# A change to a kernel

A Trainium2 kernel in Tile for eight cores. Each change is traced through the code before it is run; then its result is given, and at the end why.

## The inputs

From the reference program:

~~~python
kernel_name = 'mk_seq_preln_d1_jaxref_r4_ef8656'
~~~

The reference program's inputs, by name, type and shape, before any split over the cores:

~~~text
L0_attn_hidden_states: bfloat16 [1, 2048, 512]
L0_attn_in_proj_w: bfloat16 [512, 2576]
L0_attn_conv_w: bfloat16 [1536, 4]
L0_attn_conv_b: bfloat16 [1536]
L0_attn_dt_bias: bfloat16 [16]
L0_attn_A_log: bfloat16 [16]
L0_attn_D: bfloat16 [16]
L0_attn_norm_w: bfloat16 [1024]
L0_attn_out_proj_w: bfloat16 [1024, 512]
L0_attn_ln1_w: bfloat16 [512]
L0_attn_ln2_w: bfloat16 [512]
L0_attn_gate_w: bfloat16 [512, 2048]
L0_attn_up_w: bfloat16 [512, 2048]
L0_attn_down_w: bfloat16 [2048, 512]
L0_ffn_Wr: bfloat16 [512, 8]
L0_ffn_Wg: bfloat16 [8, 512, 352]
L0_ffn_Wu: bfloat16 [8, 512, 352]
L0_ffn_Wd: bfloat16 [8, 352, 512]
~~~

## The kernel

This version passes the check below.

~~~python
from contextlib import ExitStack
import numpy as np
import ml_dtypes
import concourse.bass as bass
import concourse.tile as tile
from concourse import mybir
from concourse.kernels.custom_comms.operand import DstId, remote_transfer
from concourse.libnrt import (
    PhysicalAddress,
    get_dma_mask_from_physical,
    logical_to_physical_core_id,
)
BF = mybir.dt.bfloat16
F32 = mybir.dt.float32
U32 = mybir.dt.uint32
AF = mybir.ActivationFunctionType
OP = mybir.AluOpType
AX = mybir.AxisListType
P = 128
NCORE = 8
GROUPS = [list(range(8))]
T = 256
D = 512
H = 16
EPS = 1e-5
NSLOT = 64
A = "L0_attn_"
def input_shard_spec():
    return {}
def bc(ap, axis, n):
    ap = ap.unsqueeze(axis)
    shape = list(ap.shape)
    shape[axis] = n
    return ap.to_broadcast(shape)
def to_first(arm):
    rank = arm.logical % NCORE
    def route(r):
        src = logical_to_physical_core_id(arm.logical - rank + r, arm.node_id_4, trn_type="TRN2")
        dst = logical_to_physical_core_id(arm.logical - rank, arm.node_id_4, trn_type="TRN2")
        return dst, get_dma_mask_from_physical(src, dst)
    dst, mask = route(rank)
    total = sum(bin(route(r)[1]).count("1") for r in range(NCORE))
    return rank, dst, mask, total
def kernel(tc, ins, outs):
    nc = tc.nc
    out = outs[0]
    bf16 = ml_dtypes.bfloat16
    ident_np = np.eye(P).astype(bf16)
    tri_np = np.triu(np.ones((P, P), np.float32))
    mneg_np = np.where(np.tril(np.ones((P, P)), -1) > 0, -1e30, 0.0).astype(bf16)
    swap_np = np.roll(np.eye(P), 64, axis=1).astype(bf16)
    sel48_np = np.zeros((P, H), np.float32)
    selc_np = np.zeros((48, 8, 2, 64), np.float32)
    for h in range(H):
        for s in range(3):
            sel48_np[s * H + h, h] = 1.0
            selc_np[s * H + h, h // 2, h % 2, :] = 1.0
    selc_np = selc_np.reshape(48, 1024).astype(bf16)
    const_np = np.concatenate(
        [ident_np, tri_np.view(bf16), mneg_np, swap_np, sel48_np.astype(bf16)], axis=1)
    NC_ = const_np.shape[1]
    const2_np = np.concatenate(
        [np.triu(np.ones((P, P))).astype(bf16),
         np.tile(np.arange(1, 129, dtype=np.float32), (P, 1)).view(bf16)], axis=1)
    core_np = np.zeros((NCORE, 24), np.float32)
    for r in range(NCORE):
        core_np[r, :r] = 1.0
        core_np[r, 8] = 1.0 if r > 0 else 0.0
        core_np[r, 16:24] = np.arange(8)
    const_d = nc.inline_tensor(const_np, name="c_const")
    selc_d = nc.inline_tensor(selc_np, name="c_selc")
    const2_d = nc.inline_tensor(const2_np, name="c_const2")
    core_d = nc.inline_tensor(core_np.astype(bf16), name="c_core")
    with (
        tc.tile_pool(name="wts", bufs=1) as wp,
        tc.tile_pool(name="const", bufs=1) as cp,
        tc.tile_pool(name="act", bufs=1) as ap_,
        tc.tile_pool(name="wk", bufs=2) as wk,
        tc.tile_pool(name="ps", bufs=8, space=bass.MemoryType.PSUM) as pp,
        ExitStack() as ordered,
    ):
        def bank(dt=F32):
            n = 512 if dt == F32 else 1024
            return pp.tile([P, n], dt, name="bank", tag="bank")
        ET = mybir.EngineType
        ordered.enter_context(tc.manual_schedule(engines={ET.PE, ET.DVE, ET.Activation, ET.Pool, ET.SP}))
        pid = nc.sync.partition_id()
        x = ins[A + "hidden_states"][0]
        xt = cp.tile([P, 2, D], BF, name="xt")
        xh = cp.tile([3, D], BF, name="xh")
        rows = cp.tile([1, 72], BF, name="rows")
        const = cp.tile([P, NC_], BF, name="const")
        vrow = cp.tile([16, P], BF, name="vrow")
        vrow2 = cp.tile([12, P], BF, name="vrow2")
        flag = cp.tile([3, 1], BF, name="flag")
        wrow = cp.tile([12, 512], BF, name="wrow")
        selc = cp.tile([48, 1024], BF, name="selc")
        ident = const[:, 0:128]
        tri = const[:, 128:384].bitcast(F32)
        mneg = const[:, 384:512]
        swap = const[:, 512:640]
        sel48 = const[0:48, 640:656]
        nc.scalar.dma_start(out=const[:], in_=const_d[:, :])
        nc.sync.dma_start(
            out=xt[:], in_=x[bass.ds(pid * T, T), :].rearrange("(c p) d -> p c d", p=P))
        nc.sync.dma_start(out=xh[:], in_=x[bass.ds(((pid + 7) % 8) * T + T - 3, 3), :])
        nc.gpsimd.dma_start(out=wrow[:], in_=ins[A + "conv_w"].rearrange("(t p) k -> t (p k)", p=P))
        nc.gpsimd.dma_start(out=vrow[0:4, :], in_=ins[A + "ln1_w"].rearrange("(k p) -> k p", p=P))
        nc.gpsimd.dma_start(out=vrow[4:16, :], in_=ins[A + "conv_b"].rearrange("(t p) -> t p", p=P))
        nc.scalar.dma_start(out=rows[:, 0:16], in_=ins[A + "dt_bias"][:].unsqueeze(0))
        nc.scalar.dma_start(out=rows[:, 16:32], in_=ins[A + "A_log"][:].unsqueeze(0))
        nc.gpsimd.dma_start(out=rows[:, 32:48], in_=ins[A + "D"][:].unsqueeze(0))
        pid_a = nc.scalar.partition_id()
        nc.scalar.dma_start(out=rows[:, 48:72], in_=core_d[bass.ds(pid_a, 1), :])
        nc.scalar.dma_start(out=flag[:], in_=core_d[bass.ds(pid_a, 1), 8:9].to_broadcast([3, 1]))
        win_d = ins[A + "in_proj_w"].rearrange("(k p) n -> p k n", p=P)
        w_in = wp.tile([P, 4, 1552], BF, name="w_in", tag="WA")
        w_z = wp.tile([P, 4, 1024], BF, name="w_z", tag="WB")
        for k in range(2):
            (nc.scalar if k else nc.sync).dma_start(out=w_in[:, 2 * k:2 * k + 2], in_=win_d[:, 2 * k:2 * k + 2, 1024:2576])
        nc.sync.dma_start(out=w_z[:], in_=win_d[:, :, 0:1024])
        nc.sync.dma_start(out=vrow2[0:4, :], in_=ins[A + "ln2_w"].rearrange("(k p) -> k p", p=P))
        nc.sync.dma_start(out=vrow2[4:12, :], in_=ins[A + "norm_w"].rearrange("(k p) -> k p", p=P))
        nc.sync.dma_start(out=selc[:], in_=selc_d[:, :])
        const2 = cp.tile([P, 384], BF, name="const2")
        nc.sync.dma_start(out=const2[:], in_=const2_d[:, :])
        trib = const2[:, 0:128]
        iota1 = const2[:, 128:384].bitcast(F32)
        wo = wp.tile([P, 8, D], BF, name="wo")
        nc.sync.dma_start(out=wo[:], in_=ins[A + "out_proj_w"].rearrange("(k p) n -> p k n", p=P))
        wgate = wp.tile([P, 4, 2048], BF, name="wgate", tag="WG")
        wup = wp.tile([P, 4, 2048], BF, name="wup", tag="WU")
        gd = ins[A + "gate_w"].rearrange("(k p) n -> p k n", p=P)
        ud = ins[A + "up_w"].rearrange("(k p) n -> p k n", p=P)
        def load_ffn(q):
            s = slice(q * 1024, (q + 1) * 1024)
            nc.sync.dma_start(out=wgate[:, :, s], in_=gd[:, :, s])
            nc.sync.dma_start(out=wup[:, :, s], in_=ud[:, :, s])
        load_ffn(0)
        wdown = wp.tile([P, 16, D], BF, name="wdown")
        wr = cp.tile([P, 4, 8], BF, name="wr")
        st = cp.tile([P, 3, 6], F32, name="st")
        mv = cp.tile([P, 3, 2], F32, name="mv")
        mhalf = cp.tile([P, 3], F32, name="mhalf")
        sc1 = cp.tile([P, 3, 3], F32, name="sc1")
        ones_r = cp.tile([1, P], BF, name="ones_r")
        ones_f = cp.tile([P, P], F32, name="ones_f")
        ones_b = cp.tile([P, 1], BF, name="ones_b")
        warm = cp.tile([P, 4], F32, name="warm")
        nc.gpsimd.memset(mhalf[:], -0.5)
        nc.gpsimd.memset(warm[:], 1.0)
        nc.gpsimd.tensor_tensor(out=warm[:, 1:2], in0=warm[:, 0:1], in1=mhalf[:, 0:1], op=OP.pow)
        nc.scalar.activation(out=warm[:, 2:3], in_=warm[:, 0:1], func=AF.Exp)
        nc.gpsimd.memset(ones_f[:], 1.0)
        nc.gpsimd.memset(ones_b[:], 1.0)
        nc.vector.memset(ones_r[:], 1.0)
        lm = cp.tile([P, 16, 8], F32, name="lm")
        nc.vector.memset(lm[:], 0.0)
        def stats(sl, src):
            nc.vector.bn_stats(out=st[sl], in_=src)
        wz = cp.tile([P, 512], BF, name="wz")
        nc.vector.memset(wz[:], 0.0)
        for c in range(2):
            nc.vector.bn_stats(out=st[:, c], in_=xt[:, c])
        for c in range(2):
            nc.vector.bn_aggr(out=mv[:, c], in_=st[:, c])
        nc.vector.tensor_scalar(out=sc1[:, 0:2, 0], in0=mv[:, 0:2, 1], scalar1=1.0 + EPS,
                                scalar2=EPS * EPS, op0=OP.mult, op1=OP.add)
        nc.gpsimd.tensor_tensor(out=sc1[:, 0:2, 0], in0=sc1[:, 0:2, 0], in1=mhalf[:, 0:2], op=OP.pow)
        wbank = bank()
        def warm_pe(n):
            for _ in range(n):
                nc.tensor.matmul(wbank[:], lhsT=wz[:, 0:P], rhs=wz[:], start=True, stop=True, skip_group_check=True)
        warm_pe(8)
        ptv_ = bank(BF)
        nc.tensor.transpose(out=ptv_[:, 0:16], in_=vrow[:], identity=ident[0:16, 0:16])
        for k in range(4):
            nc.tensor.transpose(out=ptv_[:, 16 + 12 * k:28 + 12 * k],
                                in_=wrow[:].rearrange("t (p k) -> t k p", k=4)[:, k], identity=ident[0:12, 0:12])
        vT = cp.tile([P, 64], F32, name="vT")
        nc.scalar.copy(out=vT[:], in_=ptv_[:, 0:64])
        ln1, cbf = vT[:, 0:4], vT[:, 4:16]
        cw = vT[:, 16:64].rearrange("p (k t) -> p k t", k=4)
        diag = ap_.tile([P, 12, 4, P], BF, name="diag", tag="bigA")
        for t in (0, 1):
            for k in range(4):
                nc.scalar.activation(out=diag[:, t, k], in_=ident, func=AF.Copy, scale=cw[:, k, t:t + 1])
        warm_pe(8)
        ht = cp.tile([P, 2, D], BF, name="ht")
        hh = cp.tile([3, D], BF, name="hh")
        xn = cp.tile([P, 2, D], F32, name="xn")
        hT = cp.tile([P, 4, 259], BF, name="hT")
        pts = [bank(BF) for c in range(3)]
        for c in range(2):
            nc.vector.tensor_scalar(out=ht[:, c], in0=xt[:, c], scalar1=mv[:, c, 0:1],
                                    scalar2=sc1[:, c, 0:1], op0=OP.subtract, op1=OP.mult)
            ptv = pts[c][:, 0:512].rearrange("p (k t) -> p k t", k=4)
            for k in range(4):
                nc.tensor.transpose(out=ptv[:, k, :], in_=ht[:, c, k * P:(k + 1) * P], identity=ident)
        prow = bank()
        nc.tensor.matmul(prow[:, 0:72], lhsT=ones_r[:], rhs=rows[:], start=True, stop=True)
        bcr = cp.tile([P, 72], F32, name="bcr")
        nc.scalar.copy(out=bcr[:], in_=prow[:, 0:72])
        dtb, alog, dsk = bcr[:, 0:16], bcr[:, 16:32], bcr[:, 32:48]
        coret, iota = bcr[:, 48:64], bcr[:, 64:72]
        ea = cp.tile([P, H], F32, name="ea")
        nc.scalar.activation(out=ea[:], in_=alog, func=AF.Exp)
        nc.vector.bn_stats(out=st[0:3, 2], in_=xh[:])
        nc.vector.bn_aggr(out=mv[0:3, 2], in_=st[0:3, 2])
        nc.vector.tensor_scalar(out=sc1[0:3, 2, 0:1], in0=mv[0:3, 2, 1:2], scalar1=1.0 + EPS,
                                scalar2=EPS * EPS, op0=OP.mult, op1=OP.add)
        nc.gpsimd.tensor_tensor(out=sc1[0:3, 2, 0:1], in0=sc1[0:3, 2, 0:1], in1=mhalf[0:3, 0:1], op=OP.pow)
        for c in range(2):
            nc.vector.tensor_tensor(out=hT[:, :, 3 + c * P:3 + (c + 1) * P],
                                    in0=pts[c][:, 0:512].rearrange("p (k t) -> p k t", k=4),
                                    in1=bc(ln1, 2, P), op=OP.mult)
        nc.vector.tensor_tensor(out=sc1[0:3, 2, 0:1], in0=sc1[0:3, 2, 0:1], in1=flag[:], op=OP.mult)
        nc.vector.tensor_scalar(out=hh[:], in0=xh[:], scalar1=mv[0:3, 2, 0:1],
                                scalar2=sc1[0:3, 2, 0:1], op0=OP.subtract, op1=OP.mult)
        pthv = pts[2][:, 0:16].rearrange("p (k t) -> p k t", k=4)
        def halo():
            for k in range(4):
                nc.tensor.transpose(out=pthv[:, k, 0:3], in_=hh[:, k * P:(k + 1) * P], identity=ident[0:3, 0:3])
            nc.vector.tensor_tensor(out=hT[:, :, 0:3], in0=pthv[:, :, 0:3], in1=bc(ln1, 2, 3), op=OP.mult)
        recv = ap_.tile([P, 8, 528], BF, name="recv", tag="RA")
        exchange = ExitStack()
        cc = exchange.enter_context(tc.collective(replica_groups=GROUPS, shared_outs=[recv[:]], sems=1))
        for t in range(2, 12):
            nc.gpsimd.tensor_tensor(out=diag[:, t], in0=bc(ident, 1, 4), in1=bc(cw[:, :, t], 2, P), op=OP.mult)
        pdt = bank()
        for c in range(2):
            for k in range(4):
                nc.tensor.matmul(pdt[:, c * H:(c + 1) * H], lhsT=hT[:, k, 3 + c * P:3 + (c + 1) * P],
                                 rhs=w_in[:, k, 1536:1552], start=(k == 0), stop=(k == 3))
        halo()
        dt = cp.tile([P, 2, H], F32, name="dt")
        s_ = [cp.tile([P, 2, H], F32, name=f"sp{i}") for i in range(6)]
        xr, au, u, w1, ln_, dd = s_
        nc.vector.tensor_tensor(out=xr[:], in0=pdt[:, 0:32].rearrange("p (c h) -> p c h", c=2),
                                in1=bc(dtb, 1, 2), op=OP.add)
        nc.vector.scalar_tensor_tensor(out=au[:], in0=xr[:], scalar=-1.0, in1=xr[:], op0=OP.mult, op1=OP.min)
        nc.scalar.activation(out=u[:], in_=au[:], func=AF.Exp)
        nc.vector.tensor_scalar(out=w1[:], in0=u[:], scalar1=2.0, scalar2=None, op0=OP.add)
        nc.vector.reciprocal(out=w1[:], in_=w1[:])
        nc.vector.scalar_tensor_tensor(out=dd[:], in0=u[:], scalar=2.0, in1=w1[:], op0=OP.mult, op1=OP.mult)
        nc.vector.scalar_tensor_tensor(out=w1[:], in0=dd[:], scalar=0.25, in1=dd[:], op0=OP.mult, op1=OP.mult)
        nc.vector.tensor_scalar(out=ln_[:], in0=w1[:], scalar1=1.0 / 13, scalar2=None, op0=OP.mult)
        for n in (11, 9, 7, 5, 3):
            nc.vector.scalar_tensor_tensor(out=ln_[:], in0=ln_[:], scalar=1.0 / n, in1=w1[:], op0=OP.add, op1=OP.mult)
        nc.vector.scalar_tensor_tensor(out=ln_[:], in0=ln_[:], scalar=1.0, in1=dd[:], op0=OP.add, op1=OP.mult)
        nc.vector.scalar_tensor_tensor(out=dt[:], in0=xr[:], scalar=0.0, in1=ln_[:], op0=OP.max, op1=OP.add)
        dA = cp.tile([P, 2, H], F32, name="dA")
        nc.vector.scalar_tensor_tensor(out=dA[:], in0=dt[:], scalar=-1.0, in1=bc(ea[:], 1, 2),
                                       op0=OP.mult, op1=OP.mult)
        pre = ap_.tile([P, 12, 259], BF, name="pre", tag="Q0")
        cact = ap_.tile([P, 12, T], BF, name="cact", tag="Q1")
        def in_proj(t):
            ps = bank()
            for k in range(4):
                nc.tensor.matmul(ps[:, 0:259], lhsT=w_in[:, k, t * P:(t + 1) * P], rhs=hT[:, k, :],
                                 start=(k == 0), stop=(k == 3))
            if t < 6:
                nc.scalar.copy(out=pre[:, t], in_=ps[:, 0:259])
            else:
                nc.vector.tensor_copy(out=pre[:, t], in_=ps[:, 0:259])
        def conv_act(t, pcv):
            nc.scalar.activation(out=cact[:, t], in_=pcv[:, 0:T], func=AF.Silu, bias=cbf[:, t:t + 1])
        def conv(t):
            pcv = bank()
            for k in range(4):
                nc.tensor.matmul(pcv[:, 0:T], lhsT=diag[:, t, k, :], rhs=pre[:, t, k:k + T],
                                 start=(k == 0), stop=(k == 3))
            conv_act(t, pcv)
        in_proj(0)
        in_proj(1)
        in_proj(2)
        conv(0)
        in_proj(3)
        conv(1)
        in_proj(4)
        conv(2)
        conv(3)
        pc = bank()
        dA2 = dA[:].rearrange("p c h -> p (c h)")
        nc.tensor.matmul(pc[:, 0:32], lhsT=tri, rhs=dA2, start=True, stop=True)
        nc.tensor.matmul(pc[:, 32:64], lhsT=ones_f[:], rhs=dA2, start=True, stop=True)
        dac = cp.tile([P, 2, H], F32, name="dac")
        tot = cp.tile([P, 2, H], F32, name="tot")
        nc.vector.tensor_copy(out=dac[:].rearrange("p c h -> p (c h)"), in_=pc[:, 0:32])
        nc.vector.tensor_copy(out=tot[:].rearrange("p c h -> p (c h)"), in_=pc[:, 32:64])
        dif = cp.tile([P, 2, H], F32, name="dif")
        nc.vector.tensor_tensor(out=dif[:], in0=tot[:], in1=dac[:], op=OP.subtract)
        ds = cp.tile([P, 2, H], F32, name="ds")
        nc.scalar.activation(out=ds[:], in_=dif[:], func=AF.Exp)
        dtd = cp.tile([P, 2, H], BF, name="dtd")
        nc.vector.tensor_tensor(out=dtd[:], in0=ds[:], in1=dt[:], op=OP.mult)
        totc = cp.tile([P, 2, 8], F32, name="totc")
        for hf in range(2):
            rs_ = slice(hf * 64, (hf + 1) * 64)
            nc.vector.tensor_copy(
                out=totc[rs_], in_=tot[rs_].rearrange("p c (t f) -> p c t f", f=2)[:, :, :, hf])
        cdec = cp.tile([P, 2, 8], F32, name="cdec")
        nc.scalar.activation(out=cdec[:], in_=totc[:], func=AF.Exp)
        in_proj(5)
        xb_tok = ap_.tile([P, 2, 512], BF, name="xb_tok")
        for c in range(2):
            pt = bank(BF)
            for t in range(4):
                nc.tensor.transpose(out=pt[:, t * P:(t + 1) * P], in_=cact[:, t, c * P:(c + 1) * P],
                                    identity=ident)
            nc.vector.tensor_copy(out=xb_tok[:, c], in_=pt[:, 0:512])
        def heads(tile_, c):
            return tile_[:, c].rearrange("p (g j n) -> p g j n", g=4, j=4)
        def per_head(s, c):
            return bc(s[:, c].rearrange("p (g j) -> p g j", g=4), 3, 64)
        xdtd = ap_.tile([P, 2, 1024], BF, name="xdtd", tag="Q2")
        xdt = ap_.tile([P, 2, 1024], BF, name="xdt", tag="Q3")
        xD = ap_.tile([P, 2, 1024], BF, name="xD", tag="Q4")
        xvs = [bc(xb_tok[:, c, 0:256].rearrange("p (g n) -> p g n", g=4), 2, 4) for c in range(2)]
        for c in range(2):
            eng = nc.gpsimd if c else nc.vector
            eng.tensor_tensor(out=heads(xdtd, c), in0=xvs[c], in1=per_head(dtd, c), op=OP.mult)
        conv(4)
        in_proj(6)
        conv(5)
        in_proj(7)
        pst = []
        for c in range(2):
            ps = bank()
            for g in range(4):
                for hf in range(2):
                    nc.tensor.matmul(
                        ps[hf * 64:(hf + 1) * 64, g * P:(g + 1) * P].rearrange("p (a n) -> p a n", a=2),
                        lhsT=xb_tok[:, c, 256 + g * 64:256 + (g + 1) * 64],
                        rhs=xdtd[:, c, g * 256:(g + 1) * 256].rearrange("p (a f n) -> p a f n", a=2, f=2)[:, :, hf],
                        start=True, stop=True, skip_group_check=True)
            pst.append(ps)
        stA = ap_.tile([P, 8, 64], F32, name="stA", tag="ST")
        send = ap_.tile([P, 528], BF, name="send")
        nc.scalar.copy(out=stA[:].rearrange("p k n -> p (k n)"), in_=pst[0][:])
        stmp = ap_.tile([P, 8, 64], F32, name="stmp", tag="SB")
        nc.vector.tensor_tensor(out=stmp[:], in0=pst[0][:].rearrange("p (k n) -> p k n", k=8),
                                in1=bc(cdec[:, 1], 2, 64), op=OP.mult)
        nc.vector.tensor_tensor(out=send[:, 0:512].rearrange("p (n k) -> p k n", k=8), in0=stmp[:],
                                in1=pst[1][:].rearrange("p (k n) -> p k n", k=8), op=OP.add)
        nc.vector.tensor_tensor(out=send[:, 512:528].bitcast(F32), in0=totc[:, 0], in1=totc[:, 1], op=OP.add)
        zs = ap_.tile([P, 8, T], BF, name="zs", tag="Q5")
        mt = ap_.tile([P, 2, H, P], BF, name="mt", tag="MT")
        ed = ap_.tile([P, 8, T], BF, name="ed", tag="Q2")
        cs = ap_.tile([P, 8, T], BF, name="cs", tag="Q6")
        inc = cc.remote_dma_broadcast_einops(recv[:], send[:], remote_sem=cc.sems[0],
                                             repeat="R p f -> S p R f")
        nc.gpsimd.memset(wgate[:, 0, 1024:1026], 0.0)
        load_ffn(1)
        nc.sync.dma_start(out=wdown[:], in_=ins[A + "down_w"].rearrange("(k p) n -> p k n", p=P))
        nc.sync.dma_start(out=wr[:], in_=ins["L0_ffn_Wr"].rearrange("(k p) e -> p k e", p=P))
        for c in range(2):
            nc.gpsimd.tensor_tensor(out=heads(xD, c), in0=xvs[c],
                                    in1=bc(dsk.rearrange("p (g j) -> p g j", g=4), 3, 64), op=OP.mult)
        for c in range(2):
            nc.gpsimd.tensor_tensor(out=heads(xdt, c), in0=xvs[c], in1=per_head(dt, c), op=OP.mult)
        nc.vector.tensor_scalar(out=sc1[:, 0:2, 1], in0=mv[:, 0:2, 1], scalar1=EPS, scalar2=None, op0=OP.add)
        nc.gpsimd.tensor_tensor(out=sc1[:, 0:2, 1], in0=sc1[:, 0:2, 1], in1=mhalf[:, 0:2], op=OP.pow)
        d3 = cp.tile([P, 2, 3, H], BF, name="d3")
        r1 = cp.tile([P, 2, H], F32, name="r1")
        r2 = cp.tile([P, 2, H], F32, name="r2")
        nc.vector.tensor_copy(out=d3[:, :, 0], in_=dac[:])
        nc.vector.tensor_tensor(out=r1[:], in0=dac[:], in1=d3[:, :, 0], op=OP.subtract)
        nc.vector.tensor_copy(out=d3[:, :, 1], in_=r1[:])
        nc.vector.tensor_tensor(out=r2[:], in0=r1[:], in1=d3[:, :, 1], op=OP.subtract)
        nc.vector.tensor_copy(out=d3[:, :, 2], in_=r2[:])
        pv2 = bank(BF)
        nc.tensor.transpose(out=pv2[:, 0:12], in_=vrow2[:], identity=ident[0:12, 0:12])
        vT2 = cp.tile([P, 12], F32, name="vT2")
        nc.vector.tensor_copy(out=vT2[:], in_=pv2[:, 0:12])
        ln2, nw = vT2[:, 0:4], vT2[:, 4:12]
        conv(6)
        in_proj(8)
        pbs = bank()
        nc.tensor.matmul(pbs[:].rearrange("p (a t) -> p a t", a=2), lhsT=swap, rhs=cact[:, 2:4], start=True,
                         stop=True)
        bsw = cp.tile([P, 2, T], BF, name="bsw")
        nc.vector.tensor_copy(out=bsw[:].rearrange("p a t -> p (a t)"), in_=pbs[:])
        conv(7)
        in_proj(9)
        pd = bank(BF)
        for c in range(2):
            nc.tensor.transpose(out=pd[0:48, c * P:(c + 1) * P],
                                in_=d3[:, c].rearrange("p s h -> p (s h)"), identity=ident)
        dT = cp.tile([48, 2, P], BF, name="dT")
        nc.vector.tensor_copy(out=dT[:].rearrange("p c t -> p (c t)"), in_=pd[0:48, 0:256])
        dTn = cp.tile([48, 2, P], BF, name="dTn")
        nc.scalar.activation(out=dTn[:].rearrange("p c t -> p (c t)"), in_=pd[0:48, 0:256], func=AF.Copy, scale=-1.0)
        conv(8)
        in_proj(10)
        conv(9)
        in_proj(11)
        conv(10)
        conv(11)
        def z_proj(b):
            ps = bank()
            for i in range(2):
                for k in range(4):
                    nc.tensor.matmul(ps[:, i * T:(i + 1) * T],
                                     lhsT=w_z[:, k, (2 * b + i) * P:(2 * b + i + 1) * P],
                                     rhs=hT[:, k, 3:259], start=(k == 0), stop=(k == 3))
            nc.scalar.copy(out=zs[:, 2 * b:2 * b + 2].rearrange("p a t -> p (a t)"), in_=ps[:])
        dbank = {}
        on_pe = [(1, 1), (1, 2), (1, 3)]
        def decay_init(c, un):
            if (c, un) in on_pe:
                return
            gp, hf = un // 2, un % 2
            h0 = 8 * gp + hf
            ps = bank()
            nc.vector.tensor_tensor(out=ps[:].rearrange("p (j q) -> p j q", j=4), in0=bc(mneg, 1, 4),
                                    in1=bc(dac[:, c, h0:h0 + 7:2], 2, P), op=OP.subtract)
            dbank[c, un] = ps
        def decay(c, un):
            gp, hf = un // 2, un % 2
            h0 = 8 * gp + hf
            pe = (c, un) in on_pe
            ps = bank() if pe else dbank.pop((c, un))
            psv = ps[:].rearrange("p (j q) -> p j q", j=4)
            for j in range(4):
                nc.tensor.matmul(psv[:, j], lhsT=bc(sel48[:, h0 + 2 * j], 1, P), rhs=dT[:, c],
                                 start=pe and j == 0, stop=not pe and j == 3, skip_group_check=True)
            if pe:
                nc.tensor.matmul(psv, lhsT=dTn[:, c], rhs=bc(sel48[:, h0:h0 + 7:2], 2, P),
                                 start=False, stop=False, skip_group_check=True)
                nc.tensor.matmul(psv, lhsT=ident, rhs=bc(mneg, 1, 4), start=False, stop=True,
                                 skip_group_check=True)
            lx = wk.tile([P, 512], BF, name="lx", tag="bk", bufs=7)
            nc.scalar.activation(out=lx[:], in_=ps[:], func=AF.Exp)
            pg = bank()
            hs = slice(hf * 64, (hf + 1) * 64)
            for gl in range(2):
                g = 2 * gp + gl
                bt = cact[hs, 2 + gp] if gl == hf else bsw[hs, gp]
                nc.tensor.matmul(pg[:, gl * 256:(gl + 1) * 256].rearrange("p (a q) -> p a q", a=2),
                                 lhsT=bt[:, c * P:(c + 1) * P],
                                 rhs=cact[hs, 4 + 2 * g:6 + 2 * g, c * P:(c + 1) * P], start=True, stop=True,
                                 skip_group_check=True)
            nc.vector.tensor_tensor(out=mt[:, c, 4 * un:4 * un + 4].rearrange("p j q -> p (j q)"),
                                    in0=pg[:], in1=lx[:], op=OP.mult)
        def cscale(b):
            ps = bank()
            for i in range(2):
                t = 2 * b + i
                nc.tensor.matmul(ps[:, i * T:(i + 1) * T], lhsT=selc[:, t * P:(t + 1) * P],
                                 rhs=dT[:].rearrange("p c t -> p (c t)"), start=True, stop=True)
            nc.scalar.activation(out=ed[:, 2 * b:2 * b + 2].rearrange("p a t -> p (a t)"), in_=ps[:], func=AF.Exp)
            nc.gpsimd.tensor_tensor(out=cs[:, 2 * b:2 * b + 2], in0=cact[:, 4 + 2 * b:6 + 2 * b],
                                    in1=ed[:, 2 * b:2 * b + 2], op=OP.mult)
        prev = ap_.tile([P, 2, 8, 64], BF, name="prev")
        wgt = cp.tile([P, 8, 8], BF, name="wgt")
        wex = cp.tile([P, 8, 8], F32, name="wex")
        suf = cp.tile([P, 3, 16, 8], F32, name="suf")
        nc.vector.memset(suf[:], 0.0)
        def weigh():
            nc.vector.tensor_tensor(out=lm[:, 0:8], in0=recv[:, :, 512:528].bitcast(F32),
                                    in1=bc(coret[:, 0:8], 2, 8), op=OP.mult)
            nc.vector.tensor_tensor(out=suf[:, 0, 0:8], in0=lm[:, 1:9], in1=lm[:, 2:10], op=OP.add)
            nc.vector.tensor_tensor(out=suf[:, 1, 0:8], in0=suf[:, 0, 0:8], in1=suf[:, 0, 2:10], op=OP.add)
            nc.vector.tensor_tensor(out=suf[:, 2, 0:8], in0=suf[:, 1, 0:8], in1=suf[:, 1, 4:12], op=OP.add)
            nc.scalar.activation(out=wex[:], in_=suf[:, 2, 0:8], func=AF.Exp)
            nc.vector.tensor_tensor(out=wgt[:], in0=wex[:], in1=bc(coret[:, 0:8], 2, 8), op=OP.mult)
            for j in range(8):
                nc.vector.tensor_tensor(out=recv[:, j, 0:512].rearrange("p (n k) -> p n k", k=8),
                                        in0=recv[:, j, 0:512].rearrange("p (n k) -> p n k", k=8),
                                        in1=bc(wgt[:, j], 1, 64), op=OP.mult)
        def entering():
            pp_ = bank()
            order = range(8)
            for i, j in enumerate(order):
                nc.tensor.matmul(pp_[:], lhsT=ident, rhs=recv[:, j, 0:512], start=(i == 0), stop=(i == 7))
            nc.scalar.copy(out=prev[:, 0], in_=pp_[:].rearrange("p (n k) -> p k n", k=8))
            ptmp = ap_.tile([P, 8, 64], F32, name="ptmp", tag="SB")
            nc.vector.tensor_tensor(out=ptmp[:], in0=pp_[:].rearrange("p (n k) -> p k n", k=8),
                                    in1=bc(cdec[:, 0], 2, 64), op=OP.mult)
            nc.vector.tensor_tensor(out=prev[:, 1], in0=ptmp[:], in1=stA[:], op=OP.add)
        yz = ap_.tile([P, 8, T], BF, name="yz", tag="Q7")
        sq = ap_.tile([P, 8, T], BF, name="sq", tag="SQ")
        ybk = [[None, None], [None, None]]
        def y_diag(c):
            for b in range(2):
                py = bank()
                for i in range(4):
                    k = 4 * b + i
                    nc.tensor.matmul(py[:, i * P:(i + 1) * P], lhsT=xD[:, c, k * P:(k + 1) * P],
                                     rhs=ident, start=(i == 0), stop=False, skip_group_check=True)
                for i in range(4):
                    for f in range(2):
                        h = 8 * b + 2 * i + f
                        nc.tensor.matmul(py[f * 64:(f + 1) * 64, i * P:(i + 1) * P],
                                         lhsT=xdt[:, c, h * 64:(h + 1) * 64], rhs=mt[:, c, 8 * b + 4 * f + i],
                                         start=False, stop=False, skip_group_check=True)
                ybk[c][b] = py
        def y_off(c):
            cc_ = slice(c * P, (c + 1) * P)
            for b in range(2):
                py = ybk[c][b]
                for i in range(4):
                    for f in range(2):
                        t = 4 * b + i
                        fs = slice(f * 64, (f + 1) * 64)
                        nc.tensor.matmul(py[fs, i * P:(i + 1) * P], lhsT=prev[fs, c, t, :],
                                         rhs=cs[fs, t, cc_], start=False, stop=True, skip_group_check=True)
                nc.vector.tensor_tensor(out=yz[:, 4 * b:4 * b + 4, cc_],
                                        in0=py[:].rearrange("p (a t) -> p a t", a=4),
                                        in1=zs[:, 4 * b:4 * b + 4, cc_], op=OP.mult)
                nc.scalar.activation(out=sq[:, 4 * b:4 * b + 4, cc_], in_=yz[:, 4 * b:4 * b + 4, cc_],
                                     func=AF.Square)
        units = [(c, un) for c in range(2) for un in range(4)]
        decay_init(*units[0])
        decay_init(*units[1])
        for i in range(4):
            decay(*units[i])
            decay_init(*units[i + 2])
            cscale(i)
            if i % 2:
                z_proj(i // 2)
        cc.wait_inc(cc.sems[0], inc, acquire=[recv[:]])
        exchange.close()
        for k in range(8):
            nc.gpsimd.tensor_tensor(out=wo[:, k], in0=wo[:, k], in1=nw[:, k:k + 1].to_broadcast([P, D]),
                                    op=OP.mult)
        weigh()
        y_diag(0)
        decay(*units[4])
        z_proj(2)
        decay(*units[5])
        z_proj(3)
        for c in range(2):
            nc.gpsimd.tensor_scalar(out=xn[:, c], in0=xt[:, c], scalar1=mv[:, c, 0:1],
                                    scalar2=sc1[:, c, 1:2], op0=OP.subtract, op1=OP.mult)
        decay(*units[6])
        decay(*units[7])
        entering()
        for b in range(4):
            nc.scalar.activation(out=zs[:, 2 * b:2 * b + 2], in_=zs[:, 2 * b:2 * b + 2], func=AF.Silu)
        h1 = xn
        h2T = cp.tile([P, 2, 4, P], BF, name="h2T")
        xh1 = xn
        def out_proj(c):
            po = bank()
            pss = bank()
            for k in range(8):
                nc.tensor.matmul(po[:], lhsT=yz[:, k, c * P:(c + 1) * P], rhs=wo[:, k],
                                 start=(k == 0), stop=(k == 7))
            for k in range(8):
                nc.tensor.matmul(pss[:, 0:1], lhsT=sq[:, k, c * P:(c + 1) * P], rhs=ones_b[:],
                                 start=(k == 0), stop=(k == 7))
            rs = wk.tile([P, 4], F32, name="rs")
            nc.vector.tensor_scalar(out=rs[:, 0:1], in0=pss[:, 0:1], scalar1=1.0 / 1024, scalar2=EPS,
                                    op0=OP.mult, op1=OP.add)
            nc.gpsimd.tensor_tensor(out=rs[:, 0:1], in0=rs[:, 0:1], in1=mhalf[:, 0:1], op=OP.pow)
            return po, rs
        def norm2(c, po, rs):
            nc.vector.scalar_tensor_tensor(out=h1[:, c], in0=po[:], scalar=rs[:, 0:1], in1=xn[:, c],
                                           op0=OP.mult, op1=OP.add)
            junk = wk.tile([P, D], BF, name="junk", tag="bk", bufs=7)
            nc.scalar.activation(out=junk[:], in_=h1[:, c], func=AF.Square, accum_out=rs[:, 1:2])
            nc.vector.tensor_scalar(out=rs[:, 2:3], in0=rs[:, 1:2], scalar1=1.0 / D, scalar2=EPS,
                                    op0=OP.mult, op1=OP.add)
            nc.gpsimd.tensor_tensor(out=rs[:, 2:3], in0=rs[:, 2:3], in1=mhalf[:, 0:1], op=OP.pow)
            h2 = wk.tile([P, D], BF, name="h2", tag="bk", bufs=7)
            nc.vector.tensor_scalar(out=h2[:], in0=h1[:, c], scalar1=rs[:, 2:3], scalar2=None, op0=OP.mult)
            return h2
        def residual(c):
            nc.gpsimd.tensor_tensor(out=xh1[:, c], in0=h1[:, c], in1=xt[:, c], op=OP.add)
        def transpose_h2(c, h2):
            pt = bank(BF)
            ptv = pt[:, 0:512].rearrange("p (k t) -> p k t", k=4)
            for k in range(4):
                nc.tensor.transpose(out=ptv[:, k, :], in_=h2[:, k * P:(k + 1) * P], identity=ident)
            nc.vector.tensor_tensor(out=h2T[:, c], in0=ptv, in1=bc(ln2, 2, P), op=OP.mult)
        y_off(0)
        y_diag(1)
        po0 = out_proj(0)
        y_off(1)
        h2s = [norm2(0, *po0)]
        po1 = out_proj(1)
        transpose_h2(0, h2s[0])
        fa = ap_.tile([P, 2, 16, P], BF, name="fa", tag="MT")
        def ffn(c, b):
            pg = bank()
            pu = bank()
            for i in range(4):
                for k in range(4):
                    nc.tensor.matmul(pg[:, i * P:(i + 1) * P], lhsT=wgate[:, k, (4 * b + i) * P:(4 * b + i + 1) * P],
                                     rhs=h2T[:, c, k], start=(k == 0), stop=(k == 3))
            sg = wk.tile([P, 512], BF, name="sg", tag="bk", bufs=7)
            nc.scalar.activation(out=sg[:], in_=pg[:], func=AF.Silu)
            for i in range(4):
                for k in range(4):
                    nc.tensor.matmul(pu[:, i * P:(i + 1) * P], lhsT=wup[:, k, (4 * b + i) * P:(4 * b + i + 1) * P],
                                     rhs=h2T[:, c, k], start=(k == 0), stop=(k == 3))
            nc.vector.tensor_tensor(out=fa[:, c, 4 * b:4 * b + 4].rearrange("p f t -> p (f t)"), in0=pu[:],
                                    in1=sg[:], op=OP.mult)
        wg, wu = [], []
        for q in range(4):
            for i, (nm, lst) in enumerate((("Wg", wg), ("Wu", wu))):
                w = ap_.tile([P, 8, 352], BF, name=f"{nm}{q}", tag=f"Q{(0, 2, 3, 4, 1, 6, 5, 7)[2 * q + i]}")
                nc.sync.dma_start(out=w[:], in_=ins["L0_ffn_" + nm][:, q * P:(q + 1) * P, :].rearrange(
                    "e p i -> p e i"))
                lst.append(w)
        wdd = ins["L0_ffn_Wd"]
        wds, wd_ = [], []
        for i, tg in enumerate(("WA", "WB")):
            w = wp.tile([P, 4, 3, D], BF, name=f"wd{i}", tag=tg)
            wd_.append(w)
            for e in range(4):
                nc.sync.dma_start(out=w[:, e, 0:2], in_=wdd[4 * i + e, 0:256, :].rearrange("(k p) n -> p k n", p=P))
            nc.sync.dma_start(out=w[32:128, :, 2], in_=wdd[4 * i:4 * i + 4, 256:352, :].rearrange("e p n -> p e n"))
            wds += [w[:, e] for e in range(4)]
        x2 = xn
        xnT = cp.tile([P, 2, 4, P], BF, name="xnT")
        cT = cp.tile([8, 2, P], BF, name="cT")
        x2 = xn
        xnT = cp.tile([P, 2, 4, P], BF, name="xnT")
        S = ap_.tile([P, 2, 8, NSLOT], BF, name="S", tag="SB")
        STt = ap_.tile([P, 2, 4, P], BF, name="STt", tag="ST")
        xg = ap_.tile([P, 2, 4, 512], BF, name="xg", tag="bigA")
        posm = cp.tile([P, 2, 8], F32, name="posm")
        cmb = cp.tile([P, 2, 8], BF, name="cmb")
        sel = cp.tile([P, 2, 8], BF, name="sel")
        xn2s = {}
        def down(c):
            pdn = bank()
            for k in range(16):
                nc.tensor.matmul(pdn[:], lhsT=fa[:, c, k], rhs=wdown[:, k], start=(k == 0), stop=(k == 15))
            nc.vector.tensor_tensor(out=x2[:, c], in0=pdn[:], in1=xh1[:, c], op=OP.add)
            s6 = wk.tile([P, 6], F32, name="s6")
            m2 = wk.tile([P, 4], F32, name="m2")
            nc.vector.bn_stats(out=s6[:], in_=x2[:, c])
            nc.vector.bn_aggr(out=m2[:, 0:2], in_=s6[:])
            nc.vector.tensor_scalar(out=m2[:, 2:3], in0=m2[:, 1:2], scalar1=EPS, scalar2=None, op0=OP.add)
            nc.gpsimd.tensor_tensor(out=m2[:, 2:3], in0=m2[:, 2:3], in1=mhalf[:, 0:1], op=OP.pow)
            xn2s[c] = xn2 = cp.tile([P, D], BF, name=f"xn2{c}")
            nc.vector.tensor_scalar(out=xn2[:], in0=x2[:, c], scalar1=m2[:, 0:1], scalar2=m2[:, 2:3],
                                    op0=OP.subtract, op1=OP.mult)
        def transpose_x2(c):
            xn2 = xn2s[c]
            pt = bank(BF)
            ptv = pt[:, 0:512].rearrange("p (k t) -> p k t", k=4)
            for k in range(4):
                nc.tensor.transpose(out=ptv[:, k, :], in_=xn2[:, k * P:(k + 1) * P], identity=ident)
            nc.vector.tensor_copy(out=xnT[:, c], in_=ptv)
        def route(c):
            pr_ = bank()
            for k in range(4):
                nc.tensor.matmul(pr_[:, 0:8], lhsT=xnT[:, c, k], rhs=wr[:, k], start=(k == 0), stop=(k == 3))
            lg = wk.tile([P, 8], F32, name="lg")
            top = wk.tile([P, 8], F32, name="top")
            idx = wk.tile([P, 8], U32, name="idx")
            idf = wk.tile([P, 2], F32, name="idf")
            pb = wk.tile([P, 4], F32, name="pb")
            oh = wk.tile([P, 2, 8], F32, name="oh")
            nc.vector.tensor_copy(out=lg[:], in_=pr_[:, 0:8])
            nc.vector.max(out=top[:], in_=lg[:])
            nc.vector.max_index(out=idx[:], in_max=top[:], in_values=lg[:])
            nc.vector.tensor_copy(out=idf[:], in_=idx[:, 0:2])
            nc.vector.tensor_tensor(out=pb[:, 0:1], in0=top[:, 1:2], in1=top[:, 0:1], op=OP.subtract)
            nc.scalar.activation(out=pb[:, 1:2], in_=pb[:, 0:1], func=AF.Tanh, scale=0.5)
            nc.vector.tensor_scalar(out=pb[:, 2:3], in0=pb[:, 1:2], scalar1=-0.5, scalar2=0.5, op0=OP.mult,
                                    op1=OP.add)
            nc.vector.tensor_scalar(out=pb[:, 3:4], in0=pb[:, 1:2], scalar1=0.5, scalar2=0.5, op0=OP.mult,
                                    op1=OP.add)
            for i in range(2):
                nc.vector.tensor_scalar(out=oh[:, i], in0=iota, scalar1=idf[:, i:i + 1],
                                        scalar2=pb[:, 2 + i:3 + i], op0=OP.is_equal, op1=OP.mult)
            nc.vector.tensor_tensor(out=cmb[:, c], in0=oh[:, 0], in1=oh[:, 1], op=OP.add)
            nc.vector.tensor_scalar(out=sel[:, c], in0=cmb[:, c], scalar1=0.0, scalar2=None, op0=OP.is_gt)
        def place(c):
            pos = bank()
            nc.tensor.matmul(pos[:, 0:8], lhsT=trib, rhs=sel[:, c], start=True, stop=True)
            nc.vector.tensor_tensor(out=posm[:, c], in0=pos[:, 0:8], in1=sel[:, c], op=OP.mult)
        def select(c, rnd):
            lo = rnd * NSLOT
            nc.vector.tensor_tensor(out=S[:, c], in0=bc(iota1[:, lo:lo + NSLOT], 1, 8), in1=bc(posm[:, c], 2, NSLOT),
                                    op=OP.is_equal)
        def gather(c):
            for k in range(4):
                ps = bank()
                nc.tensor.matmul(ps[:], lhsT=xn2s[c][:, k * P:(k + 1) * P],
                                 rhs=S[:, c].rearrange("p e s -> p (e s)"), start=True, stop=True)
                if k % 2:
                    nc.scalar.copy(out=xg[:, c, k], in_=ps[:])
                else:
                    nc.vector.tensor_copy(out=xg[:, c, k], in_=ps[:])
        def weight(c):
            sw = wk.tile([P, 8, NSLOT], BF, name="sw", tag="bk", bufs=7)
            nc.vector.tensor_tensor(out=sw[:], in0=S[:, c], in1=bc(cmb[:, c], 2, NSLOT), op=OP.mult)
            return sw
        def weight_t(c, sw):
            pt = bank(BF)
            swf = sw[:].rearrange("p e s -> p (e s)")
            for q in range(4):
                nc.tensor.transpose(out=pt[:, q * P:(q + 1) * P], in_=swf[:, q * P:(q + 1) * P], identity=ident)
            nc.vector.tensor_copy(out=STt[:, c].rearrange("p q t -> p (q t)"), in_=pt[:, 0:512])
        moe_sb = wp.tile([P, 2, 7, 512], BF, name="moe_sb", tag="WG")
        hs = [moe_sb[:, c, 0:3].rearrange("p a b -> p (a b)").rearrange("p (e i s) -> p e i s", e=8, i=3)
              for c in range(2)]
        ysb = [moe_sb[:, c, 3:7] for c in range(2)]
        def expert_up(c, q):
            pg = bank()
            pu = bank()
            for ps, w in ((pg, wg), (pu, wu)):
                for e2 in range(2):
                    e = 2 * q + e2
                    for i in range(3):
                        o = (3 * e2 + i) * NSLOT
                        i0 = (0, 128, 224)[i]
                        for k in range(4):
                            nc.tensor.matmul(ps[:, o:o + NSLOT], lhsT=w[k][:, e, i0:i0 + P],
                                             rhs=xg[:, c, k, e * NSLOT:(e + 1) * NSLOT],
                                             start=(k == 0), stop=(k == 3))
            n = 6 * NSLOT
            sg = wk.tile([P, 512], BF, name="sg", tag="bk", bufs=7)
            nc.scalar.activation(out=sg[:, 0:n], in_=pg[:, 0:n], func=AF.Silu)
            nc.vector.tensor_tensor(out=hs[c][:, 2 * q:2 * q + 2].rearrange("p e i s -> p (e i s)"), in0=pu[:, 0:n],
                                    in1=sg[:, 0:n], op=OP.mult)
        def expert_down(c, q):
            py = bank()
            for i in range(3):
                for e2 in range(2):
                    e = 2 * q + e2
                    nc.tensor.matmul(py[e2 * 64:(e2 + 1) * 64, :], lhsT=hs[c][:, e, i], rhs=wds[e][:, i],
                                     start=(i == 0), stop=(i == 2), skip_group_check=True)
            if q % 2:
                nc.vector.tensor_copy(out=ysb[c][:, q], in_=py[:])
            else:
                nc.scalar.copy(out=ysb[c][:, q], in_=py[:])
        def scatter(c):
            pf = bank()
            for q in range(4):
                nc.tensor.matmul(pf[:], lhsT=STt[:, c, q], rhs=ysb[c][:, q], start=(q == 0), stop=(q == 3))
            return pf
        every = [ap_.tile([P, 8, D], BF, name="every0", tag="MT"), wp.tile([P, 8, D], BF, name="every1", tag="WU")]
        gathering = ExitStack()
        def send_out(c):
            for arm in tc.SwitchCoreId([ET.Pool], n=256):
                rank, dst, mask, total = to_first(arm)
                pa = PhysicalAddress.from_phys(dst)
                gc.remote_dma_fused([remote_transfer(
                    dst_ids=[DstId(rid=pa.rid, pnc=pa.pnc)], dma_engine_mask=mask, remote_sem=gc.sems[c].sem,
                    src=fin[:, c], dst=every[c][:, rank])])
                if rank == 0:
                    gc.wait_inc(gc.sems[c], total, acquire=[every[c][:]])
            nc.sync.dma_start(out=out[0].rearrange("(r c p) d -> c p r d", r=8, c=2)[c], in_=every[c][:])
        fin = ap_.tile([P, 2, D], BF, name="fin", tag="RA")
        h2s.append(norm2(1, *po1))
        ffn(0, 0)
        ffn(0, 1)
        transpose_h2(1, h2s[1])
        residual(0)
        residual(1)
        ffn(0, 2)
        ffn(0, 3)
        for w in wd_:
            nc.vector.memset(w[0:32, :, 2], 0.0)
        down(0)
        ffn(1, 0)
        transpose_x2(0)
        ffn(1, 1)
        route(0)
        ffn(1, 2)
        place(0)
        select(0, 0)
        ffn(1, 3)
        gather(0)
        sw = weight(0)
        down(1)
        weight_t(0, sw)
        expert_up(0, 0)
        for c in range(2):
            nc.gpsimd.memset(every[c][:], 0.0)
        gc = gathering.enter_context(
            tc.collective(replica_groups=GROUPS, shared_outs=[every[0][:], every[1][:]], sems=2))
        expert_up(0, 1)
        transpose_x2(1)
        expert_down(0, 0)
        expert_up(0, 2)
        route(1)
        expert_down(0, 1)
        expert_up(0, 3)
        place(1)
        select(1, 0)
        expert_down(0, 2)
        gather(1)
        sw = weight(1)
        expert_down(0, 3)
        pf0 = scatter(0)
        weight_t(1, sw)
        nc.vector.tensor_tensor(out=fin[:, 0], in0=pf0[:], in1=x2[:, 0], op=OP.add)
        send_out(0)
        expert_up(1, 0)
        expert_up(1, 1)
        expert_down(1, 0)
        expert_up(1, 2)
        expert_down(1, 1)
        expert_up(1, 3)
        expert_down(1, 2)
        expert_down(1, 3)
        pf1 = scatter(1)
        nc.vector.tensor_tensor(out=fin[:, 1], in0=pf1[:], in1=x2[:, 1], op=OP.add)
        send_out(1)
        gathering.close()
~~~

## The check

Each version is built for the chip and then run in the instruction-level simulator with its race detector on. The run must end, and the outputs must be finite and agree with the reference within bounds. A version can fail by a data race, a semaphore race, a deadlock, NaN or inf, wrong values, a read of memory that it has not written, or a refusal by the build. The simulator fills memory that was never written with NaN and refuses most reads of bytes that still belong to an earlier tile. Tile gives a tile its slot at its first write; tiles of one tag take their slots in the order in which the code first writes them, while other ready work may be reordered; a deadlock over slots is found when the kernel is built.

## Change 1, to the kernel above

~~~diff
--- before.py
+++ after.py
@@ -676,34 +676,34 @@
             pos = bank()
             nc.tensor.matmul(pos[:, 0:8], lhsT=trib, rhs=sel[:, c], start=True, stop=True)
             nc.vector.tensor_tensor(out=posm[:, c], in0=pos[:, 0:8], in1=sel[:, c], op=OP.mult)
-        def select(c, rnd):
+        def select(c, b, rnd):
             lo = rnd * NSLOT
-            nc.vector.tensor_tensor(out=S[:, c], in0=bc(iota1[:, lo:lo + NSLOT], 1, 8), in1=bc(posm[:, c], 2, NSLOT),
+            nc.vector.tensor_tensor(out=S[:, b], in0=bc(iota1[:, lo:lo + NSLOT], 1, 8), in1=bc(posm[:, c], 2, NSLOT),
                                     op=OP.is_equal)
-        def gather(c):
+        def gather(c, b):
             for k in range(4):
                 ps = bank()
                 nc.tensor.matmul(ps[:], lhsT=xn2s[c][:, k * P:(k + 1) * P],
-                                 rhs=S[:, c].rearrange("p e s -> p (e s)"), start=True, stop=True)
+                                 rhs=S[:, b].rearrange("p e s -> p (e s)"), start=True, stop=True)
                 if k % 2:
-                    nc.scalar.copy(out=xg[:, c, k], in_=ps[:])
+                    nc.scalar.copy(out=xg[:, b, k], in_=ps[:])
                 else:
-                    nc.vector.tensor_copy(out=xg[:, c, k], in_=ps[:])
-        def weight(c):
+                    nc.vector.tensor_copy(out=xg[:, b, k], in_=ps[:])
+        def weight(c, b):
             sw = wk.tile([P, 8, NSLOT], BF, name="sw", tag="bk", bufs=7)
-            nc.vector.tensor_tensor(out=sw[:], in0=S[:, c], in1=bc(cmb[:, c], 2, NSLOT), op=OP.mult)
+            nc.vector.tensor_tensor(out=sw[:], in0=S[:, b], in1=bc(cmb[:, c], 2, NSLOT), op=OP.mult)
             return sw
-        def weight_t(c, sw):
+        def weight_t(b, sw):
             pt = bank(BF)
             swf = sw[:].rearrange("p e s -> p (e s)")
             for q in range(4):
                 nc.tensor.transpose(out=pt[:, q * P:(q + 1) * P], in_=swf[:, q * P:(q + 1) * P], identity=ident)
-            nc.vector.tensor_copy(out=STt[:, c].rearrange("p q t -> p (q t)"), in_=pt[:, 0:512])
+            nc.vector.tensor_copy(out=STt[:, b].rearrange("p q t -> p (q t)"), in_=pt[:, 0:512])
         moe_sb = wp.tile([P, 2, 7, 512], BF, name="moe_sb", tag="WG")
         hs = [moe_sb[:, c, 0:3].rearrange("p a b -> p (a b)").rearrange("p (e i s) -> p e i s", e=8, i=3)
               for c in range(2)]
         ysb = [moe_sb[:, c, 3:7] for c in range(2)]
-        def expert_up(c, q):
+        def expert_up(b, q):
             pg = bank()
             pu = bank()
             for ps, w in ((pg, wg), (pu, wu)):
@@ -714,29 +714,49 @@
                         i0 = (0, 128, 224)[i]
                         for k in range(4):
                             nc.tensor.matmul(ps[:, o:o + NSLOT], lhsT=w[k][:, e, i0:i0 + P],
-                                             rhs=xg[:, c, k, e * NSLOT:(e + 1) * NSLOT],
+                                             rhs=xg[:, b, k, e * NSLOT:(e + 1) * NSLOT],
                                              start=(k == 0), stop=(k == 3))
             n = 6 * NSLOT
             sg = wk.tile([P, 512], BF, name="sg", tag="bk", bufs=7)
             nc.scalar.activation(out=sg[:, 0:n], in_=pg[:, 0:n], func=AF.Silu)
-            nc.vector.tensor_tensor(out=hs[c][:, 2 * q:2 * q + 2].rearrange("p e i s -> p (e i s)"), in0=pu[:, 0:n],
+            nc.vector.tensor_tensor(out=hs[b][:, 2 * q:2 * q + 2].rearrange("p e i s -> p (e i s)"), in0=pu[:, 0:n],
                                     in1=sg[:, 0:n], op=OP.mult)
-        def expert_down(c, q):
+        def expert_down(b, q):
             py = bank()
             for i in range(3):
                 for e2 in range(2):
                     e = 2 * q + e2
-                    nc.tensor.matmul(py[e2 * 64:(e2 + 1) * 64, :], lhsT=hs[c][:, e, i], rhs=wds[e][:, i],
+                    nc.tensor.matmul(py[e2 * 64:(e2 + 1) * 64, :], lhsT=hs[b][:, e, i], rhs=wds[e][:, i],
                                      start=(i == 0), stop=(i == 2), skip_group_check=True)
             if q % 2:
-                nc.vector.tensor_copy(out=ysb[c][:, q], in_=py[:])
+                nc.vector.tensor_copy(out=ysb[b][:, q], in_=py[:])
             else:
-                nc.scalar.copy(out=ysb[c][:, q], in_=py[:])
-        def scatter(c):
+                nc.scalar.copy(out=ysb[b][:, q], in_=py[:])
+        def scatter(b):
             pf = bank()
             for q in range(4):
-                nc.tensor.matmul(pf[:], lhsT=STt[:, c, q], rhs=ysb[c][:, q], start=(q == 0), stop=(q == 3))
+                nc.tensor.matmul(pf[:], lhsT=STt[:, b, q], rhs=ysb[b][:, q], start=(q == 0), stop=(q == 3))
             return pf
+        def overflowing():
+            cnt = bank()
+            nc.tensor.matmul(cnt[0:1, 0:16], lhsT=ones_b[:], rhs=sel[:].rearrange("p c e -> p (c e)"), start=True,
+                             stop=True)
+            over = cp.tile([1, 2], F32, name="over")
+            overi = cp.tile([1, 1], mybir.dt.int32, name="overi")
+            nc.vector.tensor_reduce(out=over[:, 0:1], in_=cnt[0:1, 0:16], axis=AX.X, op=OP.max)
+            nc.vector.tensor_scalar(out=overi[:], in0=over[:, 0:1], scalar1=float(NSLOT), scalar2=None, op0=OP.is_gt)
+            return overi
+        def second_round(c):
+            select(c, 0, 1)
+            gather(c, 0)
+            sw = weight(c, 0)
+            weight_t(0, sw)
+            for q in range(4):
+                expert_up(0, q)
+            for q in range(4):
+                expert_down(0, q)
+            pf = scatter(0)
+            nc.vector.tensor_tensor(out=x2[:, c], in0=pf[:], in1=x2[:, c], op=OP.add)
         every = [ap_.tile([P, 8, D], BF, name="every0", tag="MT"), wp.tile([P, 8, D], BF, name="every1", tag="WU")]
         gathering = ExitStack()
         def send_out(c):
@@ -767,10 +787,10 @@
         route(0)
         ffn(1, 2)
         place(0)
-        select(0, 0)
+        select(0, 0, 0)
         ffn(1, 3)
-        gather(0)
-        sw = weight(0)
+        gather(0, 0)
+        sw = weight(0, 0)
         down(1)
         weight_t(0, sw)
         expert_up(0, 0)
@@ -786,17 +806,22 @@
         expert_down(0, 1)
         expert_up(0, 3)
         place(1)
-        select(1, 0)
+        select(1, 1, 0)
+        overi = overflowing()
         expert_down(0, 2)
-        gather(1)
-        sw = weight(1)
+        gather(1, 1)
+        sw = weight(1, 1)
         expert_down(0, 3)
         pf0 = scatter(0)
         weight_t(1, sw)
+        expert_up(1, 0)
+        expert_up(1, 1)
+        over = nc.values_load(overi[0:1, 0:1], engines=[ET.PE, ET.DVE, ET.Activation], min_val=0, max_val=1)
+        with tc.If(over > 0):
+            for c in range(2):
+                second_round(c)
         nc.vector.tensor_tensor(out=fin[:, 0], in0=pf0[:], in1=x2[:, 0], op=OP.add)
         send_out(0)
-        expert_up(1, 0)
-        expert_up(1, 1)
         expert_down(1, 0)
         expert_up(1, 2)
         expert_down(1, 1)
~~~

### Trace

1. The diff, hunk by hunk.
 - `select`, `gather` and `weight` take a buffer index `b` apart from the chunk `c`. S, xg and STt are indexed by `b`; posm, xn2s and cmb by `c`.
 - `weight_t`, `expert_up`, `expert_down` and `scatter` rename `c` to `b`, touching hs, ysb, xg, STt.
 - New `overflowing()`: one bank `cnt`, two const tiles `over` [1,2] F32 and `overi` [1,1] int32.
 - New `second_round(c)`: everything at `b`=0, round 1, ending with an add into `x2[:, c]`.
 - Calls: `select(0, 0, 0)`, `gather(0, 0)`, `weight(0, 0)`, then the `1, 1` forms; `overi = overflowing()` after `select(1, 1, 0)`.
 - `expert_up(1, 0)` and `expert_up(1, 1)` move ahead of the `fin[:, 0]` add and `send_out(0)`. Between them stand `nc.values_load` on PE, DVE, Activation and `with tc.If(over > 0)`.

2. Do the renamed helpers still do round 0 as before? Chunk 0 has c=b=0, chunk 1 has c=b=1, so `S[:, 1]` is built from `posm[:, 1]`, `xg[:, 1]` from `xn2s[1]`, `STt[:, 1]` from `sw`. With `rnd`=0, `lo`=0 and `iota1[:, 0:64]` holds 1..64. No call of `select`, `gather` or `weight` keeps the old argument count; `weight_t(0, sw)` and `weight_t(1, sw)` match `(b, sw)`. Same addresses as before.

3. `overflowing()`: shapes and legality. lhsT is `ones_b` [128,1], set by `nc.gpsimd.memset(ones_b[:], 1.0)`; rhs is sel [128,2,8] flattened to 16 columns, both bf16. The output is `cnt[0:1, 0:16]`: one partition, 64 bytes of a 2 KiB bank. Counts are at most 128, exact in fp32.
 Is all of sel written? `route(0)` writes `sel[:, 0]`, `route(1)` writes `sel[:, 1]`; the call follows `place(1)`, so both are.

4. The reduction. `nc.vector.tensor_reduce(out=over[:, 0:1], in_=cnt[0:1, 0:16], axis=AX.X, op=OP.max)` reads PSUM on VectorE along the free dimension, with an fp32 output, so no low-precision accumulation. The next operation reads `over[:, 0:1]` only; column 1 stays unwritten and unread. `overi` is int32 in SBUF and receives 0 or 1, which fits `min_val=0, max_val=1`. New const bytes are a few per partition before padding, so space growth is small.

5. `values_load` reads `overi[0:1, 0:1]` on three engines. Who wrote those bytes? VectorE, in `overflowing()`, under the tile returned as `overi`. The read of a pool tile is a tracked dependency, so PE and Activation wait for that VectorE write. The local `over` inside the function is a separate name from the later register value.

6. Which engines does the body of the If use? `select` VectorE; `gather` PE, Activation and VectorE; `weight` VectorE; `weight_t` PE and VectorE; `expert_up` PE, Activation, VectorE; `expert_down` the same; `scatter` PE; the final add VectorE. No Pool, no SP, no DMA. The three engines of `values_load` are exactly the set needed. `SwitchCoreId([ET.Pool], ...)` already branches on one engine inside the manual schedule, so branching over a subset is a used form; how the builder treats the If is not printed.

7. PSUM slots. `pf0 = scatter(0)` stands before the If and is read after it by the `fin[:, 0]` add, so one of 8 banks stays held over the whole body. One body trip takes 4 (gather) + 1 (weight_t) + 8 (expert_up) + 4 (expert_down) + 1 (scatter) = 18 banks, 36 for two trips. Could a later bank need `pf0`'s slot, whose release lies behind the If?
 That would happen if slots went strictly round. The printed code decides it: `y_diag(0)` holds two banks until `y_off(0)`, and between them come decay(4) 1, z_proj(2) 1, decay(5) 2, z_proj(3) 1, decay(6) 2, decay(7) 2, entering 1, ten first writes in all. A strict round of 8 would lock there in the passing kernel, so slots come from the free ones. With seven free, the largest simultaneous need in the body is pg and pu of an expert_up plus a few in evacuation. No cycle.

8. Tag `bk`, 7 slots. Before the If, `sw` of chunk 1 is consumed by `weight_t(1, sw)`, and the `sg` of `expert_up(1, 0)` and `(1, 1)` by their own multiplies. All accessors precede the block in program order. Inside, one `sw` and four `sg` per trip, each read in the body. Nothing allocated inside is read outside.

9. Does the second round overwrite live data? It writes `S[:, 0]`, `xg[:, 0]`, `STt[:, 0]`, `hs[0]`, `ysb[0]`. Last round-0 readers: `weight(0, 0)`, `expert_up(0, 3)`, `scatter(0)`, `expert_down(0, 3)`, `scatter(0)`, all earlier in the text. Chunk 1's half, still needed by `expert_down(1, 0)` onwards, is index 1 and untouched. The trip c=1 overwrites trip c=0's buffers after its scatter; the WAR edges are tracked.

10. Arithmetic if taken. With `rnd`=1, `lo`=64 and iota is 65..128, so tokens ranked 65 and up match; unselected ones have posm 0 and match nothing. The result is added into `x2[:, c]` before either `fin` add reads it. xn2s and cmb are separate tiles and unaffected. If not taken, x2 keeps its value and the outputs equal those of the passing kernel.

11. Does the move of `expert_up(1, 0)` and `(1, 1)` starve anything? They need `xg[:, 1]`, written by `gather(1, 1)` before them. `pf0` waits longer; while it is held these take 4 banks and `weight_t` one. `send_out(0)` only starts later; its Pool code waits on `fin[:, 0]`, written by VectorE after the If. Cores may take different branches, yet the body has no remote traffic, so a skewed core only delays the first core's `wait_inc(gc.sems[c], total)`; the counts stay put.

12. Bank conflicts: the new PSUM accesses are PE writes followed by VectorE or Activation reads of the same tile. The Trainium skill's PSUM page says two engines on one bank and quadrant at once collide without arbitration; here each such pair is a tile dependency, and `pf0` owns its bank throughout. The skipped branch must leave semaphore counts consistent, which is the builder's part and not printed.

13. Weighing. No certain fault appears. The riskiest new access is the read of `pf0` beyond the conditional block, closed by the free-slot use that `y_diag(0)` to `y_off(0)` requires, together with seven other banks. The residual risk is the If inside the manual schedule and the open collective: a refusal or lock in the build. The forecast is a pass.

Verdict before the run: it passes the check (chance of passing: 70 in 100).

### Result

The version deadlocked.

~~~text
concourse.bass_interp.DeadlockException: Deadlock detected!
Tile bank_1789 (needed by I-1787, BassTileConditionalBlock from kernel.py::820) is waiting for a slot of tag 'bank' (without tag= or offset=, a tile's tag is its name) of pool 'ps' (bufs=8); only 1 of that tag's slots is held (by bank_1658), but this control-flow block can't start until as many are free as its body uses.
If the tiles on a line above must be live at the same time, raise bufs= for their tag or give some of them another tag.
Core 0, ins I-2330, InstTensorTensor from kernel.py::823 deadlocked waiting for instruction I-2058, InstTensorTensor from kernel.py::759 to complete in instruction I-2330
Core 0, ins I-2330, InstTensorTensor from kernel.py::823 deadlocked waiting for instruction I-1787, BassTileConditionalBlock from kernel.py::820 to start in instruction I-2330
Core 0, ins I-2331, BassTileSwitchBlock from kernel.py::763 deadlocked waiting for instruction I-2330, InstTensorTensor from kernel.py::823 to complete in instruction I-2331
Core 0, ins I-2620, InstDMACopy from kernel.py::771 deadlocked waiting for instruction I-2596, InstRemoteWaitInc from kernel.py::770 to complete in instruction I-2620
Core 0, ins I-2620, InstDMACopy from kernel.py::771 deadlocked waiting for instruction I-2549, InstRemoteWaitInc from kernel.py::770 to complete in instruction I-2620
Core 0, ins I-2620, InstDMACopy from kernels/tile_
~~~

## Trying a fix

The message says that bank_1789, needed by block I-1787 (line 820, `with tc.If(over > 0)`), lacks a slot: one of 8 is held, by bank_1658, and the block starts only when as many are free as its body uses. Seven are free, so the body is charged all eight; its two trips create 36 banks. The one bank live across the block is `pf0`, likely bank_1658. Its reader, the `fin[:, 0]` add (I-2330, line 823), waits for I-2058 (the `x2` add, line 759) and for the block. That closes the cycle. The change set it off by placing the block between `scatter(0)` and this reader. This repair reads `pf0` before the block yet keeps `fin[:, 0]` after the correction; accumulating into `x2[:, 0]` does both. `pf1` is created after the block.

~~~diff
--- before.py
+++ after.py
@@ -815,4 +815,5 @@
         pf0 = scatter(0)
         weight_t(1, sw)
+        nc.vector.tensor_tensor(out=x2[:, 0], in0=pf0[:], in1=x2[:, 0], op=OP.add)
         expert_up(1, 0)
         expert_up(1, 1)
@@ -821,5 +822,5 @@
             for c in range(2):
                 second_round(c)
-        nc.vector.tensor_tensor(out=fin[:, 0], in0=pf0[:], in1=x2[:, 0], op=OP.add)
+        nc.vector.tensor_copy(out=fin[:, 0], in_=x2[:, 0])
         send_out(0)
         expert_down(1, 0)
~~~

`pf0` gives up its bank before the block, so all eight can be free. Tag `bk` has no tile live across it either. Without overflow `fin[:, 0]` is the same fp32 sum rounded once to bf16; with overflow the correction adds to `x2[:, 0]` first. No tile is added, only one VectorE copy. The remaining risk is a second fault hidden by the deadlock, in the register load, the branch or the open collective. Chance of passing: 85 in 100.

The patched version passed the check.

The run confirms that moving the only read of `pf0` before the block ends the deadlock; the patched version was not run on a chip. The patch cures the fault, keeps the whole change and gives up no overlap that the code shows, only one more VectorE instruction before `send_out(0)`. A copy of `pf0` into an SBUF tile of its own before the block would also free the bank. The run does not show which branch was taken.

## Why change 1 failed

The deciding rule comes from the message: a conditional block "can't start until as many are free as its body uses". It waits until its banks are free together, before its first instruction, instead of waiting for them one by one as straight code does. Where the body uses every slot of the tag, as here, a bank that is held by a tile the body does not use, and that only a reader behind the block can free, is then never freed.

Before the change no block stood between `scatter(0)` and the `fin[:, 0]` add, so the add freed the bank as soon as its inputs were ready.

On a chip. The build stops while the instructions are being ordered, so no program exists and nothing reaches a chip.

The trace in hindsight. Step 7 went wrong. It counted the 36 banks, saw that "one of 8 banks stays held over the whole body", then closed with "With seven free, the largest simultaneous need in the body is pg and pu". That assumed that the banks for the If are waited for one by one. The evidence from `y_diag(0)` to `y_off(0)` concerns straight code only and says nothing about a block scheduled as one unit. Its count of ten first writes there is right.

The printed code showed `pf0` live across `with tc.If(over > 0):`, with its reader ordered behind the block through `x2[:, 0]`; that was the place to ask what a block needs free before it starts. Step 13 named this very access as riskiest, yet closed it on the same argument. Step 11's longer wait for `pf0` is in fact endless.

To carry over. When a `tc.If` is added, list the tiles written before it that its body does not use and whose last read cannot run until the block has, and add those of each tag to the slots that the body uses. The sum must not exceed the slots of that tag, because the block starts only when the slots that its body still lacks are free all at once. A body that uses all the slots of a tag leaves no room for one held by a tile that the body does not use.
